# A change to a kernel

A Trainium2 kernel in raw Bass. Each change is traced through the code before it is run; then its result is given, and at the end why.

## The inputs

The reference program's inputs, by name, type and shape:

~~~text
x: float32 [6250, 256]
src: int32 [100000]
dst: int32 [100000]
L0_gnn_W: float32 [256, 256]
L0_gnn_a_l: float32 [1, 4, 64]
L0_gnn_a_r: float32 [1, 4, 64]
L0_ffn_W_gat: float32 [256, 16]
L0_ffn_att_src: float32 [4, 4]
L0_ffn_att_dst: float32 [4, 4]
L0_ffn_b_gat: float32 [16]
L0_ffn_ln_gamma: float32 [16]
L0_ffn_ln_beta: float32 [16]
L0_ffn_W1: float32 [4, 256, 512]
L0_ffn_b1: float32 [4, 512]
L0_ffn_W2: float32 [4, 512, 256]
L0_ffn_b2: float32 [4, 256]
L0_ffn_edge_index: int32 [2, 131072]
~~~

## The kernel

This version passes the check below. Parts that the changes do not touch are left out, as marked.

~~~python
import numpy as np
from contextlib import ExitStack
import concourse.bass as bass
from concourse import mybir
from concourse.alu_op_type import AluOpType as ALU
F32 = mybir.dt.float32
F16 = mybir.dt.float16
BF16 = mybir.dt.bfloat16
I32 = mybir.dt.int32
F32R = mybir.dt.float32r
ACT = mybir.ActivationFunctionType
AX_X = mybir.AxisListType.X
P = 128
# ... lines 14 to 36 left out
    def wait(self, value=None):
        self.eng.wait_ge(self.sem, self.base + self.n if value is None else value)
    def enter(self, r, per_round):
        self.before, self.per_round = self.base + self.n, per_round
# ... lines 41 to 74 left out
def pairs(buf, offset, dims):
# ... lines 76 to 82 left out
    turn, up, down, first, second = [], [], [], 0, da
# ... lines 84 to 86 left out
        first, second = da, 0
# ... lines 88 to 100 left out
        self.rows = max(p for p in range(1, P + 1) if edges % p == 0 and edges // p <= SLOTS)
# ... lines 102 to 108 left out
        self.half = sb("half", [P, SLOTS // 2])
# ... lines 110 to 115 left out
        rows = dram.rearrange("(p j) -> p j", p=self.rows)
        for lo, hi in self.parts:
# ... lines 118 to 143 left out
    def short_levels(self, v, levels, after=None):
# ... lines 145 to 213 left out
        for at in range(8):
# ... lines 215 to 239 left out
        T = n_tiles
        self.J, self.T = J, T
# ... lines 242 to 250 left out
        T = n_tiles
        self.T, self.psum = T, psum
# ... lines 253 to 257 left out
        self.first, self.last = sb("first", [P, T + 1]), sb("last", [P, T])
# ... lines 259 to 268 left out
class Ranks:
    def __init__(self, sems, q, tag, tiles, J, edges, c, iota, ps_many=None, ps_next=None):
        def sem(name):
            return sems.new(f"{tag}_{name}")
        self.t, self.q, self.J, self.H, self.edges, self.c, self.iota = tiles, q, J, J // 2, edges, c, iota
# ... lines 274 to 279 left out
        q, t, T, c = self.q, self.t, self.t.T, self.c
        q.eng = v
        tile = c["iota16"][:, 0:T]
# ... lines 283 to 308 left out
    def rows(self, pe, at, first, i):
        t, H = self.t, self.H
        past = t.past[:, bass.ds(at + i, 1), :].rearrange("p o q -> p (o q)")
        for half in range(2):
            pe.wait_ge(self.s_used, first * 2 + (2 * i + half + 1))
            pe.matmul(self.ps[half], past, t.parts[:, 0, half * H:(half + 1) * H], start=True, stop=False)
            pe.matmul(self.ps[half], past, t.parts[:, 1, half * H:(half + 1) * H], start=False, stop=True)\
                .then_inc(self.s_rows, 1)
    def below(self, v, at, first, i):
        t, H = self.t, self.H
        for half in range(2):
            v.wait_ge(self.s_rows, first * 2 + (2 * i + half + 1))
            v.tensor_scalar(t.less[:, half, 0:H], self.ps[half], t.node[:, bass.ds(at + i, 1)], 0.0, ALU.is_lt, ALU.add,
                            accum_out=t.n[:, bass.ds(at + i, 1), half]).then_inc(self.s_used, 1)
# ... lines 323 to 327 left out
    def nexts(self, pe, part, lo, hi):
        t = self.t
        pe.wait_ge(self.s_first, part + 1)
        pe.matmul(self.ps_next[:, lo:hi], t.shift[:, :], t.first[:, lo:hi], start=True, stop=False)
        pe.matmul(self.ps_next[:, lo:hi], t.corner[:, :], t.first[:, lo + 1:hi + 1], start=False, stop=True)\
            .then_inc(self.s_next, 1)
    def end_rows(self, pe):
        pe.wait_ge(self.s_used, 2 * self.t.T + 2)
        self.count_past(pe)
# ... lines 337 to 343 left out
        t, q, at = self.t, self.q, slice(lo, hi)
# ... lines 345 to 353 left out
    def positions(self, v, part, lo, hi, start_idx):
        t, q, at = self.t, self.q, slice(lo, hi)
        q.eng = v
        v.wait_ge(self.s_next, part + 1)
        q.step(v.tensor_tensor(t.count[:, at], self.ps_next[:, at], t.first[:, at], ALU.subtract))
        q.step(v.tensor_scalar(t.last[:, at], self.ps_next[:, at], 1.0, 0.0, ALU.subtract, ALU.max))
        q.wait()
        q.step(v.tensor_scalar(t.none[:, at], t.count[:, at], 0.0, float(NOWHERE), ALU.is_equal, ALU.mult))
        q.wait()
        q.step(v.tensor_tensor(t.spare_t[:, at], t.first[:, at], t.none[:, at], ALU.add))
        q.wait()
        q.step(v.tensor_copy(start_idx[:, at], t.spare_t[:, at]))
        q.wait()
class Runs:
# ... lines 368 to 376 left out
        self.ranks = Ranks(sems, q, tag, tiles, index.J, order.rows * order.cols, c, iota)
    def load_prior(self, a):
        a.wait_ge(self.s_sorted, self.sorted)
        for lo, hi in EVENLY:
# ... lines 381 to 428 left out
    def begin_positions(self, v):
        self.ranks.bases(v)
        self.ranks.firsts(v, 0, self.ranks.t.T)
    def positions(self, v):
        x, t, q = self.index, self.ranks.t, self.q
        self.ranks.positions(v, 0, 0, t.T, x.start_idx)
        q.step(v.tensor_tensor(t.last[:, :], t.last[:, :], t.none[:, :], ALU.add))
        q.wait()
        q.step(v.tensor_scalar(x.end_idx[:, :], t.last[:, :], float(P * x.J), None, ALU.min))
        q.wait()
# ... lines 439 to 463 left out
        g.indirect_dma_start(self.starts, bass.IndirectOffsetOnAxis(ap=self.runs.start_idx[:, t:t + 1], axis=0),
                             self.own[:, t, :], None, bounds_check=P * self.J - 1, oob_is_err=False)\
# ... lines 466 to 488 left out
class Attend:
    RING = 3
    def __init__(self, nc, top, q, ctx, tag, runs, own_edge, carry, table, D, unit, picked):
# ... lines 492 to 495 left out
        J, U, W = runs.J, unit, D + 2 * HEADS
        assert J % U == 0
        self.runs, self.own_edge, self.table, self.D, self.U, self.W, self.J = runs, own_edge, table, D, U, W, J
        self.units, self.F, self.picked = J // U, D // HEADS, picked
        self.sums = nc.dram_tensor(f"{tag}_sums", [P * J + 1, W], F32, kind="Internal").ap()
        self.nothing, self.s_nothing, self.s_blank = sb("nothing", [1, W]), sem("nothing"), sem("nothing_made")
        self.carry = carry
        self.ring = [sb(f"ring{i}", [P, U, W]) for i in range(self.RING)]
# ... lines 504 to 508 left out
        self.s_stored = [sem(f"stored{i}") for i in range(self.RING)]
        self.q, self.s_drop, self.s_exp, self.s_scanned = q, sem("drop"), sem("exp"), sem("scanned")
    def gpsimd(self, g):
        U, TW = self.U, self.D + HEADS
# ... lines 513 to 520 left out
    def sync(self, sp):
        U, rows = self.U, P * self.J
        sums = self.sums[0:rows, :].rearrange("(p j) w -> p j w", p=P)
# ... lines 524 to 541 left out
    def scores(self, v, u):
        U, D, F, W, runs, q = self.U, self.D, self.F, self.W, self.runs, self.q
        rows, z = self.ring[u % self.RING], u % self.RING
        high, prior = self.high[u % 2], self.high[1 - u % 2]
        new = runs.newrun[:, u * U:(u + 1) * U]
        v.wait_ge(self.s_rows[z], 16 * sum(U - self.picked[i] for i in range(z, u + 1, self.RING)))
        raw = self.drop[:, 0, :, :]
        q.step(v.tensor_tensor(raw, self.own_edge[:, :, u * U:(u + 1) * U],
                               rows[:, :, D:D + HEADS].rearrange("p u h -> p h u"), ALU.add))
        q.step(v.tensor_copy(high[:, :, 0], prior[:, :, U]))
        q.wait()
        q.step(v.scalar_tensor_tensor(out=self.score, in0=raw, scalar=SLOPE, in1=raw, op0=ALU.mult, op1=ALU.max))
        q.wait()
        for h in range(HEADS):
            q.step(v.tensor_tensor_scan(high[:, h, 1:U + 1], new, self.score[:, h, :], prior[:, h, U:U + 1],
                                        ALU.add, ALU.max))
        q.wait()
        q.step(v.tensor_tensor(self.drop[:, 1, :, :], high[:, :, 0:U],
                               new.unsqueeze(1).to_broadcast([P, HEADS, U]), ALU.add))
        q.step(v.tensor_tensor(self.drop[:, 0, :, :], self.score[:, :, :], high[:, :, 1:U + 1], ALU.subtract))
        q.wait()
        q.step(v.tensor_tensor(self.drop[:, 1, :, :], self.drop[:, 1, :, :], high[:, :, 1:U + 1], ALU.subtract))
        q.wait()
        v.sem_inc(self.s_drop, 1)
        q.step(v.tensor_copy(rows[:, :, D + HEADS:W], high[:, :, 1:U + 1].rearrange("p h u -> p u h")))
    def weigh(self, v, u):
        self.weigh_first(v, u)
        self.weigh_second(v, u)
    def weigh_first(self, v, u):
        U, D, F, q = self.U, self.D, self.F, self.q
        rows = self.ring[u % self.RING]
# ... lines 573 to 588 left out
        rows, decay = self.ring[u % self.RING], self.factor[:, 1, :, :]
# ... lines 590 to 593 left out
        q, rows = self.q, self.ring[u % self.RING]
# ... lines 595 to 599 left out
    def exponents(self, a, u):
        a.wait_ge(self.s_drop, u + 1)
        a.activation(self.factor[:, :, :, :], self.drop[:, :, :, :], ACT.Exp).then_inc(self.s_exp, 1)
class Pick:
    COLS, SPAN, BANKS, ROUND = 4, 25, 2, 40
    SLOTS = ROUND // 2
    FEW, MANY, PAIRS, LATE = 16, 20, 6, 12
# ... lines 607 to 611 left out
        self.units, self.U, self.D, self.T = runs.J // unit, unit, D, runs.T
        self.q, self.runs, self.rows, self.att_dram, self.c = q, runs, rows, att_dram, c
# ... lines 614 to 617 left out
        self.G, S = -(-self.T // self.SPAN), self.SPAN
        assert self.n == self.chunks * self.COLS and self.n % self.ROUND == self.LATE and self.n // self.ROUND == 7
        self.lane, self.att, self.first = kept[:, 0:self.G], kept[:, self.G:self.G + D], sb("first", [P, self.ROUND], F16)
# ... lines 621 to 623 left out
        self.s_att, self.s_code, self.s_turned, self.s_codes = sem("att"), sem("code"), sem("turned"), sem("codes")
# ... lines 625 to 629 left out
        n, S, D = self.n, self.SPAN, self.D
# ... lines 631 to 636 left out
    def codes_vector(self, v):
        q, n, U, D, S, G = self.q, self.n, self.U, self.D, self.SPAN, self.G
# ... lines 639 to 644 left out
        both, pairs = self.FEW + self.MANY, self.PAIRS
        for to, shift, mask in ((whole, LANE_BITS, (1 << (COL_BITS - LANE_BITS)) - 1), (node, 0, P - 1)):
            paired = to[:, 0:pairs * both].rearrange("p (u k) -> p u k", k=both)
            last = n - self.counts[-1]
            rest = to[:, pairs * both:last].rearrange("p (u k) -> p u k", k=self.FEW)
# ... lines 650 to 672 left out
    def table_vector(self, v, spare):
        q, T, D, S, G = self.q, self.T, self.D, self.SPAN, self.G
# ... lines 675 to 679 left out
        rest = spare[:, 0:size].rearrange("p (g d s) -> p g d s", g=G, s=S)
# ... lines 681 to 708 left out
        for i, (lo, hi, rows) in enumerate(((0, 4, self.ROUND), (4, 7, self.ROUND), (7, 8, self.LATE))):
# ... lines 710 to 718 left out
    def tensor(self, pe, r, slot):
        G, per = self.G, self.ROUND // self.COLS
        i, half = divmod(slot, 2)
# ... lines 722 to 729 left out
        S, G, D = self.SPAN, self.G, self.D
# ... lines 731 to 740 left out
        first = s + s // 4
        return range(first, first + 1 + (s % 4 == 3))
    def take(self, v, slot):
        S, D = self.SPAN, self.D
        tiles = self.c["iota16"][:, 0:S].unsqueeze(1).to_broadcast([P, D, S])
# ... lines 746 to 753 left out
        chunk, half = divmod(slot, 2)
        u, first, many, i = self.chunk[chunk]
        rows = att.ring[u % att.RING]
        if half == 0 and chunk + 1 < self.chunks:
            self.hots(v, chunk + 1)
        at = first + i * self.COLS + 2 * half
# ... lines 760 to 774 left out
class Collect:
    SPACE = (3 + 4 * HEADS) * P
    def __init__(self, nc, top, q, ctx, tag, runs, att, acc, c, space, psum=None, stored=(), patches=None, mended=None):
# ... lines 778 to 783 left out
        self.runs, self.att, self.acc, self.c, self.stored = runs, att, acc, c, stored
        self.patches, self.mended = patches, mended
        W = att.W
# ... lines 787 to 797 left out
        self.s_sum, self.s_tail, self.s_two, self.s_scale = sem("sum"), sem("tail"), sem("two"), sem("scale")
# ... lines 799 to 801 left out
    def bring_tails(self, g):
        runs, att = self.runs, self.att
        limit = att.sums.shape[0] - 1
        for s_stored, value in self.stored:
            g.wait_ge(s_stored, value)
        g.wait_ge(self.s_blank, 1)
        g.indirect_dma_start(self.tail[:, :], None, att.sums,
                             bass.IndirectOffsetOnAxis(ap=runs.fix_idx[:, 0:1], axis=0),
                             bounds_check=limit, oob_is_err=False).then_inc(self.s_tail, 16)
    def patch(self, g):
        g.wait_ge(self.s_fixed, 1)
        g.indirect_dma_start(self.patches, bass.IndirectOffsetOnAxis(ap=self.runs.patch_idx[:, 0:1], axis=0),
                             self.part[:, :], None, bounds_check=self.patches.shape[0] - 1, oob_is_err=False)\
# ... lines 815 to 818 left out
        for s_mended, (lo, hi) in zip(self.s_mended, ((0, BATCH), (BATCH, self.runs.T))):
# ... lines 820 to 827 left out
        att, runs, c, D, q = self.att, self.runs, self.c, self.att.D, self.q
# ... lines 829 to 840 left out
        att, runs, c, D, F, W = self.att, self.runs, self.c, self.att.D, self.att.F, self.att.W
# ... lines 842 to 897 left out
        att, c, D, F = self.att, self.c, self.att.D, self.att.F
# ... lines 899 to 917 left out
        T, D = runs.T, att.D
# ... lines 919 to 924 left out
        self.pairs = [(i, min(i + 2, BATCH)) for i in range(0, BATCH, 2)]
# ... lines 926 to 935 left out
        do(v.tensor_scalar(self.key_t[:, :], c["iota16"][:, 0:runs.T], -float(P), self.key[:, 0:1], ALU.mult, ALU.add))
    def hots(self, v, g):
        at = slice(g * BATCH, (g + 1) * BATCH)
        v.tensor_tensor(self.hot[:, at, :], self.c["iota16"][:, :].unsqueeze(1).to_broadcast([P, BATCH, P]),
                        self.key_t[:, at].unsqueeze(2).to_broadcast([P, BATCH, P]), ALU.is_equal).then_inc(self.s_hot, 1)
# ... lines 941 to 957 left out
        (lo, hi), D = self.pairs[b], self.att.D
# ... lines 959 to 961 left out
        (lo, hi), D = self.pairs[b], self.att.D
# ... lines 963 to 972 left out
        T, D, DIM = n_tiles, w_dram.shape[1], x_dram.shape[1]
        K = DIM // P
        self.T, self.D, self.DIM, self.K, self.N, self.batches = T, D, DIM, K, x_dram.shape[0], T // BATCH
# ... lines 976 to 1004 left out
        q, D, K = self.q, self.D, self.K
# ... lines 1006 to 1060 left out
class First(Normalise):
# ... lines 1062 to 1075 left out
    def store(self, sp):
        for g in range(self.batches):
            at = slice(g * BATCH, (g + 1) * BATCH)
            sp.wait_ge(self.s_rows, (g + 1) * BATCH)
            sp.dma_start(self.table.rearrange("(t p) d -> p t d", p=P)[:, at, :], self.rows[:, g % 2, :, 0:self.D + HEADS])\
                .then_inc(self.s_tab[g % 2], 16)
        sp.wait_ge(self.s_kept, self.batches)
        sp.dma_start(self.own_table.rearrange("(t p) h -> p t h", p=P), self.own[:, :, :]).then_inc(self.s_own, 16)
        for z in range(2):
            sp.wait_ge(self.s_tab[z], 16 * len(range(z, self.batches, 2)))
        sp.wait_ge(self.s_own, 16)
# ... lines 1087 to 1173 left out
class Middle(Normalise):
    EARLY = 4
# ... lines 1176 to 1184 left out
    def store(self, sp, ffn):
        TW = self.D + HEADS
        def kept(g):
            at = slice(g * BATCH, (g + 1) * BATCH)
            sp.wait_ge(self.s_rows, g + 1)
            sp.dma_start(self.table.rearrange("(t p) d -> p t d", p=P)[:, at, :], self.rows[:, at, 0:TW]).then_inc(self.s_tab, 16)
            sp.dma_start(self.own_table.rearrange("(t p) h -> p t h", p=P)[:, at, :], self.rows[:, at, TW:TW + HEADS])\
                .then_inc(self.s_tab, 16)
        for g in range(self.batches):
            at = slice(g * BATCH, (g + 1) * BATCH)
            sp.wait_ge(self.s_added, g + 1)
            sp.dma_start(self.x_mid[:, at, :], self.x[:, at, :]).then_inc(self.s_early if g < self.EARLY else self.s_mid, 16)
            if g:
                kept(g - 1)
            if g == 5:
                sp.wait_ge(self.s_early, 16 * self.EARLY)
                ffn.load_first(sp)
        kept(self.batches - 1)
        sp.wait_ge(self.s_mid, 16 * (self.batches - self.EARLY))
        ffn.load_second(sp)
        sp.wait_ge(self.s_tab, 32 * self.batches)
    def vector(self, v):
        q, D1, F = self.q, self.col.att.D, self.col.att.F
        q.eng = v
        for g in range(self.batches):
# ... lines 1210 to 1216 left out
            sums = self.acc[:, at, 0:D1].rearrange("p t (h f) -> p t h f", h=HEADS)
# ... lines 1218 to 1230 left out
    def scalar(self, a):
        K, TW = self.K, self.D + HEADS
# ... lines 1233 to 1294 left out
class Experts:
# ... lines 1296 to 1298 left out
    def __init__(self, nc, ctx, xnT, w1_dram, b1_dram, w2_dram, b2_dram, n_tiles):
# ... lines 1300 to 1310 left out
        self.products = nc.dram_tensor("products", [self.rounds, P, E, self.BT, DIM], F32, kind="Internal").ap()
# ... lines 1312 to 1404 left out
    def store(self, a, r, n):
        e, j = divmod(n % self.STEPS, self.FT)
        if j % 2:
            (lo, hi), s_kept = self.HALVES[j // 2], self.s_kept[j // 2]
            a.wait_ge(self.s_prod, r * self.STEPS + (n + 3))
            a.dma_start(self.products[bass.ds(r + n // self.STEPS, 1), :, e, lo:hi, :].rearrange("o p t d -> (o p) t d"),
                        self.prod[:, lo:hi, :]).then_inc(s_kept, 16)
# ... lines 1412 to 1429 left out
class Mix:
# ... lines 1431 to 1434 left out
    def __init__(self, nc, ctx, gates, ffn, x, space, x_dram, out_dram, ident, banks, diagonals):
# ... lines 1436 to 1440 left out
        def sem(name):
            return ctx.enter_context(nc.semaphore(f"mix_{name}"))
# ... lines 1443 to 1496 left out
    def tensor(self, pe):
        E, DIM = self.E, self.DIM
# ... lines 1499 to 1525 left out
    def store(self, a, i):
        if i == self.BY_VECTOR:
            a.wait_ge(self.s_weighed, self.E * BATCH)
        else:
            a.wait_ge(self.s_v, self.added[i])
        self.put(a, i * BATCH, (i + 1) * BATCH)
# ... lines 1532 to 1540 left out
    def weigh(self, v, half):
        i, (lo, hi) = self.BY_VECTOR, self.HALVES[half]
        z, first = i % self.R, self.E * lo
        v.wait_ge(self.s_x[i], 16)
        self.brought(v, i, half)
        for e in range(self.E):
            for k in range(lo, hi):
                t = i * BATCH + k
                if e:
                    v.wait_ge(self.s_weighed, first + (e - 1) * (hi - lo) + (k - lo) + 1)
                v.scalar_tensor_tensor(out=self.x[:, t, :], in0=self.ring[z][:, k, e, :], scalar=self.gate[:, t, e:e + 1],
                                       in1=self.x[:, t, :], op0=ALU.mult, op1=ALU.add).then_inc(self.s_weighed, 1)
# ... lines 1553 to 1565 left out
SHORT_ROUNDS, TURNING = 1, 4
GROUPS = 3
WIDE = 33
CHAINS = GROUPS * WIDE
UNIT_STEPS = 31
class ChainIndex:
    def __init__(self, nc, ctx, tag, edges, n_tiles, kept):
        def sb(name, s, dt=F32):
            return ctx.enter_context(nc.sbuf_tensor(f"{tag}_{name}", s, dt))
# ... lines 1575 to 1583 left out
class ChainRuns:
    SPLIT = (0, 96), (96, CHAINS)
    def __init__(self, nc, sems, q, ctx, tag, index, edges, flat, tiles, att, own, own_table, starts, c):
# ... lines 1587 to 1604 left out
        self.div = [ctx.enter_context(nc.sbuf_tensor(f"{tag}_div{i}", [P, x.T], F32)) for i in range(4)]
# ... lines 1606 to 1624 left out
    def fill(self, sp):
        x = self.index
        sp.wait_ge(self.s_new, 1)
        for by_group, by_chain in (x.newrun, self.newrun), (x.endrun, self.endrun):
            for g in range(GROUPS):
                sp.dma_start(by_group[:, g, :], by_chain[g * WIDE:(g + 1) * WIDE, :]).then_inc(self.s_runs, 16)
        sp.wait_ge(self.s_index, 1)
        sp.dma_start(x.next_row[0:CHAINS - 1, :], x.first_row[1:CHAINS, :]).then_inc(self.s_following, 16)
# ... lines 1633 to 1645 left out
    def places(self, g):
        g.iota(self.place.rearrange("p (k l) -> p k l", k=self.index.steps), [[0, self.index.steps], [1, LIVE]], base=0,
               channel_multiplier=0, allow_small_or_imprecise_dtypes=True).then_inc(self.s_place, 1)
        g.wait_ge(self.s_col, 1)
# ... lines 1650 to 1660 left out
    def vector(self, v):
        x, q, c, ranks = self.index, self.q, self.c, self.ranks
        M, K = x.M, x.steps
# ... lines 1664 to 1733 left out
        whole, rest, quotient, step = [t[0:CHAINS, 0:1] for t in self.div]
# ... lines 1735 to 1776 left out
    def tensor(self, pe):
        ranks = self.ranks
# ... lines 1779 to 1792 left out
class ChainAttend:
    SUB, NSUB = 11, 3
    EARLY, LATE = range(0, 2), range(2, 3)
    def __init__(self, nc, top, q, ctx, tag, index, carry, table, D, c):
        def sb(name, s, dt=F32):
            return ctx.enter_context(nc.sbuf_tensor(f"{tag}_{name}", s, dt))
# ... lines 1799 to 1804 left out
        self.sums = nc.dram_tensor(f"{tag}_sums", [x.rows + 1, W], F32, kind="Internal").ap()
# ... lines 1806 to 1820 left out
        self.psS = [ctx.enter_context(nc.psum_tensor(f"{tag}_psS{i}", [P, 2, 512], F32)) for i in range(2)]
        self.pairs = [(a, min(a + 2, self.SUB)) for a in range(0, self.SUB, 2)]
        self.s_rows = [sem(f"rows{z}") for z in range(GROUPS)]
        self.s_stored = [[sem(f"stored{z}_{b}") for b in range(self.NSUB)] for z in range(GROUPS)]
# ... lines 1825 to 1827 left out
        self.s_exp, self.s_back, self.s_iota, self.s_msg = sem("exp"), sem("back"), sem("iota"), sem("msg")
        self.s_sum, self.s_out, self.s_carry = sem("sum"), sem("out"), sem("carry_in")
        self.s_pad_pe, self.s_pad_pool = sem("pad_pe"), sem("pad_pool")
    def gather_first(self, g, z):
        for k in range(WIDE):
            if k % self.SUB == 0:
                g.wait_ge(self.s_stored[z][k // self.SUB], 16)
                g.sem_inc(self.s_pad_pool, 1)
            at = z * WIDE + k
            g.indirect_dma_start(self.ring[z][:, k, 0:self.TW], None, self.table,
                                 bass.IndirectOffsetOnAxis(ap=self.index.col[:, at:at + 1], axis=0)).then_inc(self.s_rows[z], 16)
    def gather(self, g, n, z):
        g.wait_ge(self.s_idx, n(GROUPS, z + 1 - GROUPS))
        g.sem_inc(self.s_pad_pool, 1)
        g.wait_ge(self.s_stored[z][0], n(16, 16))
        g.sem_inc(self.s_pad_pool, 1)
        for k in range(WIDE):
            if k and k % self.SUB == 0:
                g.wait_ge(self.s_stored[z][k // self.SUB], n(16, 16))
                g.sem_inc(self.s_pad_pool, 1)
            g.indirect_dma_start(self.ring[z][:, k, 0:self.TW], None, self.table,
                                 bass.IndirectOffsetOnAxis(ap=self.idx[:, z, k:k + 1], axis=0)).then_inc(self.s_rows[z], 16)
    def sync(self, sp, own_units):
        x, K, TW = self.index, self.index.steps, self.TW
        sums = self.sums[0:x.rows, :].rearrange("(l c) w -> l c w", l=P)
        sp.wait_ge(self.s_blank, 2)
        sp.dma_start(self.sums[x.rows:x.rows + 1, :], self.nothing[:, :]).then_inc(self.s_nothing, 16)
        SUB, NP, blocks = self.SUB, len(self.pairs), self.NSUB
        per = blocks * NP + 1
        for z in range(GROUPS):
            sp.dma_start(self.own[z][:, :, :].rearrange("p l h -> p (l h)"), own_units[0, z, :, :]).then_inc(self.s_own[z], 16)
        def bring_tail(r, z):
            sp.wait_ge(self.s_rows[z], r * (16 * WIDE) + 16 * WIDE)
            for b in range(blocks):
                sp.wait_ge(self.s_stored[z][b], r * 16 + 16)
# ... lines 1863 to 1874 stand in the diff
                    .then_inc(self.s_own[z], 16)
            else:
                sp.dma_start(self.carry[z * WIDE:(z + 1) * WIDE, :],
                             self.ring[z][LIVE - 1:LIVE, :, :]).then_inc(self.s_carry, 16)
        def unit(r, z, begun, more):
            if begun:
                bring_tail(r, z)
            if z:
                finish(r, 0, z - 1, more)
            elif begun:
                finish(r, -1, GROUPS - 1, True)
            for b in range(blocks - 1):
                store(r, 0, z, b)
        for z in range(GROUPS):
            unit(0, z, False, True)
        with sp.Fori(1, K - 1) as r:
            for z in range(GROUPS):
                unit(r, z, True, True)
        for z in range(GROUPS):
            unit(K - 1, z, True, False)
# ... lines 1895 to 1901 stand in the diff
    def begin_tensor(self, pe):
        pe.sem_inc(self.s_sum, self.NSUB * len(self.pairs))
    def bring_scores(self, pe, n, z):
        rows, D, ident = self.ring[z], self.D, self.c["ident"]
        pe.wait_ge(self.s_rows[z], n(16 * WIDE, 16 * WIDE))
        pe.wait_ge(self.s_taken, n(GROUPS, z + 1))
        pe.sem_inc(self.s_pad_pe, 1)
        for h in range(HEADS):
            last = pe.transpose(self.psE[0:WIDE, h, 0:LIVE], rows[0:LIVE, :, D + h], ident[0:LIVE, 0:LIVE])
        last.then_inc(self.s_e, 1)
    def turn_weights(self, pe, n, z):
        ident = self.c["ident"]
        pe.wait_ge(self.s_exp, n(GROUPS, z + 1))
        pe.sem_inc(self.s_pad_pe, 1)
        for k in range(2 * HEADS):
            last = pe.transpose(self.psW[:, k * WIDE:(k + 1) * WIDE], self.both[:, k, :], ident[0:WIDE, 0:WIDE])
        last.then_inc(self.s_back, 1)
    def add_runs(self, pe, n, z, blocks):
        rows, TW, NP = self.ring[z], self.TW, len(self.pairs)
        per = self.NSUB * NP
        for b in blocks:
            pe.wait_ge(self.s_msg, n(GROUPS * self.NSUB, z * self.NSUB + b + 1))
            for i, (lo, hi) in enumerate(self.pairs):
                at = (z * self.NSUB + b) * NP + i
                pe.wait_ge(self.s_out, n(GROUPS * (per + 1), at + 2 + (at - 2) // per))
                for k in range(lo, hi):
                    last = pe.matmul(self.psS[at % 2][:, k - lo, 0:TW], self.hot[:, b, k, :],
                                     rows[:, b * self.SUB + k, 0:TW], start=True, stop=True)
                last.then_inc(self.s_sum, 1)
    def begin_scalar(self, a):
# ... lines 1932 to 1951 stand in the diff
        for z in range(GROUPS - 1):
            for stored in self.s_stored[z]:
                v.sem_inc(stored, 16)
    def begin_vector(self, v):
# ... lines 1956 to 1958 left out
            v.sem_inc(self.s_tail[z], 16)
        q.step(v.memset(self.held[:, :, :], -BIG))
        q.step(v.memset(self.carry[:, :], 0.0))
        q.step(v.memset(self.both[:, :, :], 0.0))
# ... lines 1963 to 1977 stand in the diff
            return bass.AP(ap.tensor, ap.offset + LIVE - 1, [list(ap.ap[0]), [-1, LIVE]])
        new = x.newrun[:, z, bass.ds(n(LIVE, 0), LIVE)]
        v.wait_ge(self.s_own[z], n(16, 16))
        v.wait_ge(self.s_e, n(GROUPS, z + 1))
        raw = self.drop[:, :, 0:LIVE]
        q.step(v.tensor_tensor(raw, self.own[z][:, :, :].rearrange("p l h -> p h l"), self.score, ALU.add))
        q.step(v.tensor_copy(self.ends[:, :], x.endrun[:, z, bass.ds(n(LIVE, 0), LIVE)]))
        v.tensor_copy(self.idx[:, z, :], x.col[:, bass.ds(n(CHAINS, CHAINS + z * WIDE), WIDE)]).then_inc(self.s_idx, 1)
# ... lines 1986 to 1996 left out
        q.step(v.tensor_tensor(self.held[:, z, :], self.held[:, z, :],
                               new[:, 0:1].to_broadcast([WIDE, HEADS]), ALU.add))
        q.wait()
        q.step(v.tensor_tensor(self.drop[:, :, 0:LIVE], self.score, self.both[:, HEADS:2 * HEADS, 0:LIVE],
# ... lines 2001 to 2007 stand in the diff
        v.sem_inc(self.s_drop, 1)
    def weigh_rows(self, v, n, z):
        D, F, TW, SUB, q = self.D, self.F, self.TW, self.SUB, self.q
        rows = self.ring[z]
        per = self.NSUB * len(self.pairs)
        v.wait_ge(self.s_out, n(GROUPS * (per + 1), z * (per + 1) + 3))
        v.wait_ge(self.s_tail[z], n(16, 16))
        for b in range(self.NSUB):
            for lo, hi in ((0, 4), (4, 8), (8, SUB)):
                lo, hi = b * SUB + lo, b * SUB + hi
                part = rows[:, lo:hi, 0:D].rearrange("p u (h f) -> p u h f", h=HEADS)
                q.step(v.tensor_tensor(part, part, self.weight[:, lo:hi, :].unsqueeze(3)
                                       .to_broadcast([P, hi - lo, HEADS, F]), ALU.mult))
            lo, hi = b * SUB, (b + 1) * SUB
            q.step(v.tensor_tensor(rows[:, lo:hi, D:TW], rows[:, lo:hi, D:TW], self.weight[:, lo:hi, :], ALU.mult))
            q.wait()
            v.sem_inc(self.s_msg, 1)
def counter(r, first):
    return lambda per, more: r * per + (first * per + more)
def constants(nc, ctx):
    def sb(name, s, dt=F32):
        return ctx.enter_context(nc.sbuf_tensor(f"const_{name}", s, dt))
# ... lines 2030 to 2032 left out
def make_constants(g, c, s_made):
# ... lines 2034 to 2038 left out
    g.iota(c["iota16"][:, :], [[1, P]], base=0, channel_multiplier=0, allow_small_or_imprecise_dtypes=True).then_inc(s_made, 1)
    g.iota(c["part_id"][:, :], [[0, 1]], base=0, channel_multiplier=1, allow_small_or_imprecise_dtypes=True).then_inc(s_made, 1)
class Gates:
    def __init__(self, nc, ctx, acc, self_rows, own, col, bias_dram, gamma_dram, beta_dram, E, parts, space):
        T, W = acc.shape[1], HEADS * E
        def sb(name, s, dt=F32):
            return ctx.enter_context(nc.sbuf_tensor(f"gate_{name}", s, dt))
        def sem(name):
            return ctx.enter_context(nc.semaphore(f"gate_{name}"))
# ... lines 2048 to 2103 left out
    def find_mended(self, v, rest):
        at = slice(BATCH, self.there.shape[1]) if rest else slice(0, BATCH)
        v.wait_ge(self.s_mended[rest], 16)
        self.q.step(v.tensor_scalar(self.there[:, at].unsqueeze(2), self.mended[:, at, self.W:self.W + 1], 0.0, None, ALU.is_gt))
        self.q.wait()
    def vector(self, v, part):
# ... lines 2110 to 2114 left out
        scores, rank, weight, gate = [t[:, at, :] for t in (self.scores, self.rank, self.weight, self.gate)]
# ... lines 2116 to 2178 left out
def gnn_moe_kernel(nc, x_dram, src, dst, W, a_l, a_r, W_gat, att_src, att_dst, b_gat, ln_gamma, ln_beta, W1, b1, W2,
                   b2, edge_index, out_dram):
    N, DIM = x_dram.shape
# ... lines 2182 to 2190 left out
    with ExitStack() as ctx:
        def sb(name, s, dt=F32, where=ctx):
            return where.enter_context(nc.sbuf_tensor(name, s, dt))
# ... lines 2194 to 2278 left out
        with ExitStack() as stage:
            att = ChainAttend(nc, sems, q, stage, "at1", chains, carry1, table1, D1, c)
            found2 = Runs(sems, q, "e2", runs, order2, tiles, c, att.iota)
            found = ChainRuns(nc, sems, q, stage, "e1", chains, E1, flat, tiles, att, own, own_table1, starts1, c)
            rest = chains.steps - SHORT_ROUNDS - TURNING
            ahead, per_round, at_last = 1, 20, 8
            shares = [range(0, 8), range(8, 14), range(0), range(14, per_round), range(0), range(0)]
            found_last = ahead + per_round * (rest - 1)
            assert 2 * TURNING == LONG and found_last + at_last == T
            n_last = counter(0, chains.steps - 1)
            n0 = counter(0, 0)
            with nc.Block() as block:
# ... lines 2291 to 2308 left out
                def _(pe):
                    found.tensor(pe)
                    att.begin_tensor(pe)
                    def weights(n, z):
                        att.bring_scores(pe, n, z)
                        if z:
                            att.add_runs(pe, n, z - 1, att.LATE)
                        att.turn_weights(pe, n, z)
                    def products(n, z):
                        att.add_runs(pe, n, z, att.EARLY)
                        if z == GROUPS - 1:
                            att.add_runs(pe, n, z, att.LATE)
# ... lines 2321 to 2336 left out
                    for i in range(ahead):
                        found2.ranks.rows(pe, 0, 0, i)
                    with pe.Fori(0, rest - 1) as r:
                        n = counter(r, SHORT_ROUNDS + TURNING)
                        for z in range(GROUPS):
                            weights(n, z)
                            for i in shares[2 * z]:
                                found2.ranks.rows(pe, r * per_round + ahead, r * per_round + ahead, i)
# ... lines 2345 to 2359 stand in the diff
                    for z in range(GROUPS):
                        att.weigh(a, n0, z)
                        att.take_sums(a, n0, z)
                    with a.Fori(0, TURNING) as r:
                        n = counter(r, SHORT_ROUNDS)
                        order2.copy_over(a, r * 2)
                        att.weigh(a, n, 0)
                        order2.copy_back(a, r * 2)
                        att.take_sums(a, n, 0)
                        order2.copy_over(a, r * 2 + 1)
                        att.weigh(a, n, 1)
                        att.take_sums(a, n, 1)
                        order2.copy_back(a, r * 2 + 1)
# ... lines 2373 to 2383 stand in the diff
                    found.vector(v)
                    order2.codes(v)
                    found.fill_runs(v)
                    att.begin_vector(v)
                    v.wait_ge(found.s_runs, 16 * 2 * GROUPS)
                    v.wait_ge(found.s_units, 16 * GROUPS)
                    for z, levels in enumerate((range(1, 6), range(6, 8), range(8, SHORT + 1))):
                        att.one_hots(v, n0, z, ChainAttend.EARLY)
# ... lines 2392 to 2412 left out
                    with v.Fori(0, rest - 1) as r:
                        n = counter(r, SHORT_ROUNDS + TURNING)
                        q.enter(r, GROUPS * UNIT_STEPS)
                        for z in range(GROUPS):
                            att.one_hots(v, n, z, ChainAttend.EARLY)
                            att.scores(v, n, z)
                            for i in shares[2 * z]:
                                found2.ranks.below(v, r * per_round + ahead, r * per_round + ahead, i)
                            att.weigh_rows(v, n, z)
# ... lines 2422 to 2438 stand in the diff
        with ExitStack() as second:
            rows2 = sb("rows2", [P, T, TW2 + HEADS], where=second)
            acc2 = sb("acc2", [P, T, TW2 + HEADS], where=second)
            xnT = sb("xnT", [P, DIM // P, T * P], where=second)
            spread = Spread(nc, sems, q, second, "at2", runs, rows2[:, :, TW2:TW2 + HEADS], own_table2, TW2 + HEADS)
            with ExitStack() as stage:
                with ExitStack() as first:
                    acc1 = sb("acc1", [P, T, TW1 + HEADS], where=first)
                    join = Join(nc, sems, q, first, "co1", chains, att, acc1, c, xnT[:, 0, :], xnT[:, 1, :])
                    mid = Middle(nc, sems, q, first, c, join, x_dram, x1, W_gat, att_dst, att_src, xnT, rows2, table2, own_table2)
# ... lines 2449 to 2478 left out
                with nc.Block() as block:
                    @block.sync
                    def _(sp):
# ... lines 2482 to 2484 left out
                        mid.store(sp, ffn)
                        gates.load(sp)
                        spread.sync(sp)
                        att.sync(sp)
                        mix.second(sp, ffn, pick.s_done)
                        att.all_stored(sp)
# ... lines 2491 to 2501 stand in the diff
                                for t in range((b - behind) * BATCH, (b - behind + 1) * BATCH):
                                    spread.set_starts(g, t)
                        g.wait_ge(mid.s_tab, 32 * mid.batches)
                        spread.first_rows(g)
                        att.gpsimd(g)
                        col.bring_tails(g)
# ... lines 2508 to 2513 left out
                    def _(v):
# ... lines 2515 to 2525 left out
                        v.wait_ge(mid.s_mid, 16 * (mid.batches - mid.EARLY))
# ... lines 2527 to 2574 left out
                    def _(a):
# ... lines 2576 to 2581 left out
                        a.wait_ge(mid.s_early, 16 * mid.EARLY)
# ... lines 2583 to 2650 left out
~~~

## The check

Each version is built for the chip and then run in the instruction-level simulator with its race detector on. The run must end, and the outputs must be finite and agree with the reference within bounds. A version can fail by a data race, a semaphore race, a deadlock, NaN or inf, wrong values, a read of memory that it has not written, or a refusal by the build. The simulator fills memory that was never written with NaN and refuses most reads of bytes that still belong to an earlier tile.

## Change 1, to the kernel above

~~~diff
--- before.py
+++ after.py
@@ -1863,12 +1863,16 @@
             sp.dma_start(self.ring[z][LIVE:P, :, 0:TW],
                          sums[LIVE - 1:LIVE, bass.ds(r * CHAINS + (z * WIDE - CHAINS), WIDE), 0:TW])\
                 .then_inc(self.s_tail[z], 16)
-        def store(r, first, z, b):
-            sp.wait_ge(self.s_out, r * (GROUPS * per) + ((first * GROUPS + z) * per + 1 + (b + 1) * NP + 2))
-            sp.dma_start(sums[:, bass.ds(r * CHAINS + (first * CHAINS + z * WIDE + b * SUB), SUB), :],
-                         self.ring[z][:, b * SUB:(b + 1) * SUB, :]).then_inc(self.s_stored[z][b], 16)
+        def store(r, first, z, b, lo=0, hi=NP):
+            sp.wait_ge(self.s_out, r * (GROUPS * per) + ((first * GROUPS + z) * per + 1 + b * NP + hi + 2))
+            lo, hi = b * SUB + self.pairs[lo][0], b * SUB + self.pairs[hi - 1][1]
+            sp.dma_start(sums[:, bass.ds(r * CHAINS + (first * CHAINS + z * WIDE + lo), hi - lo), :],
+                         self.ring[z][:, lo:hi, :]).then_inc(self.s_stored[z][b], 16)
         def finish(r, first, z, more):
-            store(r, first, z, blocks - 1)
+            last = not more and z == GROUPS - 1
+            if last:
+                store(r, first, z, blocks - 1, 0, NP - 3)
+            store(r, first, z, blocks - 1, NP - 3 if last else 0)
             if more:
                 sp.dma_start(self.own[z][:, :, :].rearrange("p l h -> p (l h)"),
                              own_units[bass.ds(r + (first + 1), 1), z, :, :].rearrange("o i n -> (o i) n"))\
@@ -1895,7 +1899,7 @@
         finish(K - 1, 0, GROUPS - 1, False)
         for z in range(GROUPS):
             for b in range(blocks):
-                sp.wait_ge(self.s_stored[z][b], 16 * (K + 1))
+                sp.wait_ge(self.s_stored[z][b], 16 * (K + 2 if (z, b) == (GROUPS - 1, blocks - 1) else K + 1))
             sp.wait_ge(self.s_tail[z], 16 * K)
         sp.wait_ge(self.s_carry, 16 * GROUPS)
         sp.wait_ge(self.s_nothing, 16)
@@ -1932,20 +1936,28 @@
         a.sem_inc(self.s_out, 2)
         a.activation(self.iota, self.c["iota16"][:, :], ACT.Copy).then_inc(self.s_iota, 1)
     def weigh(self, a, n, z):
-        TW, W = self.TW, self.W
+        self.exponents(a, n, z)
+        self.keep_highest(a, n, z)
+    def exponents(self, a, n, z):
         a.wait_ge(self.s_drop, n(GROUPS, z + 1))
         a.activation(self.both[:, 0:HEADS, :], self.drop[:, :, :], ACT.Exp).then_inc(self.s_exp, 1)
+    def keep_highest(self, a, n, z):
+        TW, W = self.TW, self.W
         a.wait_ge(self.s_back, n(GROUPS, z + 1))
         a.activation(self.ring[z][:, :, TW:W], self.highest, ACT.Copy).then_inc(self.s_out, 1)
+    def places(self, lo, hi):
+        return [(b, i) for b in range(lo, hi) for i in range(len(self.pairs))]
     def take_sums(self, a, n, z):
+        self.take_places(a, n, z, self.places(0, self.NSUB))
+    def take_places(self, a, n, z, places):
         rows, TW, NP = self.ring[z], self.TW, len(self.pairs)
         per = self.NSUB * NP
-        for b in range(self.NSUB):
-            for i, (lo, hi) in enumerate(self.pairs):
-                at = (z * self.NSUB + b) * NP + i
-                a.wait_ge(self.s_sum, n(GROUPS * per, at + 1 + per))
-                a.activation(rows[:, b * self.SUB + lo:b * self.SUB + hi, 0:TW], self.psS[at % 2][:, 0:hi - lo, 0:TW],
-                             ACT.Copy).then_inc(self.s_out, 1)
+        for b, i in places:
+            lo, hi = self.pairs[i]
+            at = (z * self.NSUB + b) * NP + i
+            a.wait_ge(self.s_sum, n(GROUPS * per, at + 1 + per))
+            a.activation(rows[:, b * self.SUB + lo:b * self.SUB + hi, 0:TW], self.psS[at % 2][:, 0:hi - lo, 0:TW],
+                         ACT.Copy).then_inc(self.s_out, 1)
     def free_slots(self, v):
         v.memset(self.nothing[:, 0:self.TW], 0.0).then_inc(self.s_blank, 1)
         v.memset(self.nothing[:, self.TW:self.W], -BIG).then_inc(self.s_blank, 1)
@@ -1963,15 +1975,15 @@
         q.wait()
         v.sem_inc(self.s_taken, 1)
         v.wait_ge(self.s_iota, 1)
-    def one_hots(self, v, n, z, blocks):
+    def one_hots(self, v, n, z, blocks, iota=None):
         x, SUB, NP, q = self.index, self.SUB, len(self.pairs), self.q
         for b in blocks:
             v.wait_ge(self.s_sum, n(GROUPS * self.NSUB * NP, (z * self.NSUB + b + 1) * NP))
             q.step(v.tensor_tensor(self.hot[:, b, :, :],
                                    x.end_lane[:, bass.ds(n(CHAINS, z * WIDE + b * SUB), SUB)].unsqueeze(2)
                                    .to_broadcast([P, SUB, P]),
-                                   self.iota.unsqueeze(1).to_broadcast([P, SUB, P]), ALU.is_equal))
-    def scores(self, v, n, z):
+                                   (self.iota if iota is None else iota).unsqueeze(1).to_broadcast([P, SUB, P]), ALU.is_equal))
+    def scores(self, v, n, z, blocks=LATE):
         x, D, TW, q = self.index, self.D, self.TW, self.q
         rows = self.ring[z]
         def backwards(ap):
@@ -2001,7 +2013,7 @@
                                ALU.subtract))
         q.step(v.tensor_tensor(self.drop[:, :, LIVE], self.held[:, z, :], self.both[:, HEADS:2 * HEADS, 0],
                                ALU.subtract))
-        self.one_hots(v, n, z, self.LATE)
+        self.one_hots(v, n, z, blocks)
         q.wait()
         q.step(v.tensor_copy(self.held[:, z, :], self.high[:, :, LIVE - 1]))
         v.sem_inc(self.s_taken, 1)
@@ -2345,15 +2357,18 @@
                             products(n, z)
                             for i in shares[2 * z + 1]:
                                 found2.ranks.rows(pe, r * per_round + ahead, r * per_round + ahead, i)
-                    for z in range(GROUPS):
-                        weights(n_last, z)
-                        if z == 0:
-                            for i in range(at_last):
-                                found2.ranks.rows(pe, found_last, found_last, i)
-                            found2.ranks.end_rows(pe)
-                        products(n_last, z)
-                        if z == 0:
-                            found2.ranks.nexts(pe, 0, 0, T)
+                    weights(n_last, 0)
+                    for i in range(at_last):
+                        found2.ranks.rows(pe, found_last, found_last, i)
+                    found2.ranks.end_rows(pe)
+                    products(n_last, 0)
+                    found2.ranks.nexts(pe, 0, 0, T)
+                    weights(n_last, 1)
+                    att.add_runs(pe, n_last, 1, range(0, 1))
+                    att.bring_scores(pe, n_last, 2)
+                    att.add_runs(pe, n_last, 1, range(1, att.NSUB))
+                    att.turn_weights(pe, n_last, 2)
+                    att.add_runs(pe, n_last, 2, range(0, att.NSUB))
                 @block.scalar
                 def _(a):
                     att.begin_scalar(a)
@@ -2373,11 +2388,20 @@
                         att.weigh(a, n, 2)
                         att.take_sums(a, n, 2)
                     found2.load_prior(a)
-                    with a.Fori(0, rest) as r:
+                    with a.Fori(0, rest - 1) as r:
                         n = counter(r, SHORT_ROUNDS + TURNING)
                         for z in range(GROUPS):
                             att.weigh(a, n, z)
                             att.take_sums(a, n, z)
+                    att.weigh(a, n_last, 0)
+                    att.take_sums(a, n_last, 0)
+                    att.weigh(a, n_last, 1)
+                    half = att.places(0, att.NSUB)[:-3]
+                    att.take_places(a, n_last, 1, half)
+                    att.exponents(a, n_last, 2)
+                    att.take_places(a, n_last, 1, att.places(0, att.NSUB)[len(half):])
+                    att.keep_highest(a, n_last, 2)
+                    att.take_sums(a, n_last, 2)
                 @block.vector
                 def _(v):
                     att.free_slots(v)
@@ -2422,17 +2446,19 @@
                             for i in shares[2 * z + 1]:
                                 found2.ranks.below(v, r * per_round + ahead, r * per_round + ahead, i)
                         q.leave(rest - 1)
-                    for z in range(GROUPS):
-                        att.one_hots(v, n_last, z, ChainAttend.EARLY)
-                        att.scores(v, n_last, z)
-                        if z == 0:
-                            for i in range(at_last):
-                                found2.ranks.below(v, found_last, found_last, i)
-                        if z == 1:
-                            found2.positions(v)
-                        att.weigh_rows(v, n_last, z)
-                        if z == 0:
-                            found2.begin_positions(v)
+                    att.one_hots(v, n_last, 0, ChainAttend.EARLY)
+                    att.scores(v, n_last, 0)
+                    for i in range(at_last):
+                        found2.ranks.below(v, found_last, found_last, i)
+                    att.weigh_rows(v, n_last, 0)
+                    found2.begin_positions(v)
+                    att.one_hots(v, n_last, 1, ChainAttend.EARLY)
+                    att.scores(v, n_last, 1)
+                    found2.positions(v)
+                    att.weigh_rows(v, n_last, 1)
+                    att.scores(v, n_last, 2, ())
+                    att.one_hots(v, n_last, 2, range(att.NSUB), c["iota16"][:, :])
+                    att.weigh_rows(v, n_last, 2)
         early.close()
         sems.clear()
         x1 = nc.dram_tensor("x_mid", [P, T, DIM], F32, kind="Internal").ap()
@@ -2491,11 +2517,12 @@
                         mix.sync(sp, col.s_mended)
                     @block.gpsimd
                     def _(g):
-                        join.bring_tails(g)
                         behind = 4
                         for b in range(mid.batches + behind):
                             if b < mid.batches:
                                 for t in range(b * BATCH, (b + 1) * BATCH):
+                                    if t == 2:
+                                        join.bring_tails(g)
                                     join.bring(g, t)
                             if b >= behind:
                                 g.wait_ge(mid.s_rows, b - behind + 1)
~~~

### Trace

1. Hunks in order.
- `store` gains `lo`/`hi`, and `finish` splits the last store (z=2, b=2). This touches `s_out`, `s_stored[2][2]`, `sums` and `ring[2]`.
- The final wait on `s_stored[2][2]` becomes `16 * (K + 2)`.
- ACT `weigh` splits into `exponents` and `keep_highest`; `take_sums` becomes `take_places`.
- `one_hots` gains `iota`, and `scores` gains `blocks`.
- PE's last round puts `bring_scores(2)` after block 0 of unit 1.
- ACT's last round leaves its loop, with `exponents(2)` moved before the last three places of unit 1.
- Vector's last round moves all `one_hots` of unit 2 behind `scores(2)`, reading `c["iota16"]`.
- `join.bring_tails(g)` moves from before the loop to before `join.bring(g, 2)`.

2. Store arithmetic. SUB=11 gives pairs (0,2),(2,4),(4,6),(6,8),(8,10),(10,11), so NP=6 and sync's `per` is 19. With `hi`=NP, `1 + b * NP + hi + 2` equals the old `1 + (b + 1) * NP + 2`. The split store waits for 38+1+12+3+2 = 56 in the last round. `s_out` starts at 2 from `a.sem_inc(self.s_out, 2)`. Units 0 and 1 add 38, `keep_highest(2)` adds 1, and the places of blocks 0, 1 and three pairs of block 2 add 15, so the sum is 56. The rows are 22..28, then 28..33. Together they cover the block, and the places still being written lie from row 28 on.

3. Does `finish` split at any other time? `last = not more and z == GROUPS - 1` is plain Python. `finish(r, -1, GROUPS - 1, True)` has `more` true, and `unit(K - 1, ...)` finishes units 0 and 1 with z below 2. Only `finish(K - 1, 0, GROUPS - 1, False)` splits. The carry DMA follows the second store's wait, which is the full count, 59 in the round.

4. Can the two stores confuse a wait on `s_stored[2][2]`? The Trainium skill, on DMA engines, warns that two DMAs in flight sharing one semaphore can fill an intermediate value early. The printed earlier waiters are `gather` and `bring_tail(K-1, 2)` at `r * 16 + 16` = 16K, and the latter precedes both stores on sync. After them only the final wait remains, at the complete total: the old K+1 plus one more DMA is K+2. No intermediate value is awaited.

5. ACT order of `s_out`. In the old form unit 1 gave +1 and 18 places, then unit 2 gave +1. In the new form there is +1, 15 places, `exponents(2)` (which increments `s_exp` only), 3 places, then `keep_highest(2)` +1. The order of `s_out` increments is unchanged, so the count formulas in `add_runs`, `weigh_rows` and `store` hold. The loop runs `rest - 1` trips and `n_last` has first K-1 = SHORT_ROUNDS+TURNING+rest-1, so no round is lost or doubled.

6. Could the new order deadlock? ACT stands at `exponents(2)` having taken places 18..32. It needs `s_drop` from `scores(2)`, which needs `s_e` from `bring_scores(2)`. On PE that comes after block 0 of unit 1, places 18..23. The last of those needs place 21 taken, which is among ACT's first fifteen. `bring_scores(2)` also needs `s_taken` 3 in the round: one from `begin_vector`, and one each from `scores(0)` and `scores(1)`. So it proceeds.

7. The tail of the cycle: PE place 35 waits for `at + 2 + (at - 2) // per` = 37+1 = 38, meaning place 33 is taken, which ACT does after `exponents(2)`. Does Vector reach `s_drop` without place 35? `scores(2, ())` runs `one_hots` over no blocks, so the wait of 54 on `s_sum` is not inside it. `s_drop` is raised at its end; only then does `one_hots(2)` wait for 42, 48 and 54. ACT resumes, takes 33, PE issues 35, ACT takes 34 and 35, PE turns weights, and `s_back` releases `keep_highest(2)`. Vector's `weigh_rows(2)` waits for 2*19+3 = 41, exactly that increment. With the old LATE argument there would have been a circle; the empty tuple cuts it.

8. Buffers crossed by the early exponent. `both[0:HEADS]` is overwritten by `exponents(2)`, last read by `turn_weights(1)`. `keep_highest(1)` earlier on ACT waited on `s_back`, so those transposes are complete. `both[HEADS:]` and `drop` are rewritten by `scores(2)`, after `weigh_rows(1)` waited on `s_out` from `keep_highest(1)`, which itself follows `exponents(1)` and `s_back`.

9. `psW` and bank conflicts. `turn_weights(2)` writes `psW` after `s_exp`, hence after `s_drop`. `weigh_rows(1)` ended with `q.wait()` before `scores(2)`, so Vector's weight reads are finished, and ACT's read of `highest` for unit 1 is earlier on its strict FIFO queue, with places between that waited on later work. Vector now builds hots while PE may turn weights. `self.iota` is written once by ACT; its bank is in left-out lines. Whether it shares `psW`'s bank does not matter for unit 2, since `c["iota16"][:, :]` is passed and is written by `g.iota`, so it is in SBUF.

10. `bring_scores(2)` now may overlap Vector's weight reads for blocks 1 and 2 of unit 1, where earlier it could overlap block 2 only. Is that a `psE`/`psW` collision? The banks are not printed. The code's old order, with `EARLY` = 0, 1 before `bring_scores`, had no wait on block 2's message, so the same pair of accesses was already unordered there in a version that passed the race detector. That is evidence for separate banks. `positions` reads `ps_next` before `weigh_rows(1)`, and `bring_scores(2)` stands behind `s_msg` of block 0, hence after `positions`. `psE` itself is protected by `s_taken`.

11. `hot`: `one_hots(2, b)` rewrites block b after `s_sum` reaches 42, 48, 54, i.e. unit 1's block b is multiplied (18 initial plus 24, 30, 36). The `q.wait()` in `weigh_rows(2)` precedes the first `s_msg`, so `add_runs(2)` reads finished hots. The iota operand is [P, P] broadcast to [P, 11, P]; both inputs are SBUF starting at partition 0. Its values were already read by ACT before `s_iota`, which Vector awaited.

12. Names. `blocks=LATE` is a default evaluated in the class body after `LATE`, and `NP` exists before `def store`. `places` belongs to `ChainRuns` too, a different class. No printed caller is broken.

13. `join.bring_tails`: `t == 2` is met exactly once for any batch size as b counts up. The bodies of Join's `bring` and of Vector's first waits are left out. A circle would need `bring(0)` or `bring(1)` to wait on something Vector does after the tail arrives; nothing printed shows that, and the tail's own DMA semaphore `s_tail` is separate in `Collect`.

14. Weighing: the counts, the dependency chain and the reuse of `both`, `hot` and `ring` all close. The riskiest new access is PE's `turn_weights(2)` beside Vector's hots, closed by `att.one_hots(v, n_last, 2, range(att.NSUB), c["iota16"][:, :])`; the riskiest wait is closed by `att.scores(v, n_last, 2, ())`. What remains open is the unseen bank layout and Join's `bring`. The forecast is a pass.

Verdict before the run: it passes the check (chance of passing: 83 in 100).

### Result

The version passed the check. It also gave the right result on a Trainium2 chip.

## Why change 1 passed

A near version failed with a data race:

~~~text
PsumBankConflict: PSUM bank conflict (core 0): PE WRITE(at1_psW) and the earlier DVE READ(at1_psW) both use PSUM bank 3, partitions 0-31, and nothing orders them: the earlier instruction is DVE instruction #1931 and engine PE is only synchronized with DVE instructions through #1928.
Prior Instruction I-8912 : DVE TensorTensor wait:S[at1_sum]>=426 out=[dt.float32@at1_hot_set+1408:[[4224, 128], [1, 1408]]] in=[dt.float16@e1_end_lane_set+770:[[792, 128], [1, 11], [0, 128]], dt.float32@at1_psW_set+264:[[512, 128], [0, 11], [1, 128]]] op=AluOpType.is_equal  update:S[vector_steps]++1
[cut]
~~~

From that version to this one:

~~~diff
--- before.py
+++ after.py
@@ -1976,5 +1976,5 @@
         v.sem_inc(self.s_taken, 1)
         v.wait_ge(self.s_iota, 1)
-    def one_hots(self, v, n, z, blocks):
+    def one_hots(self, v, n, z, blocks, iota=None):
         x, SUB, NP, q = self.index, self.SUB, len(self.pairs), self.q
         for b in blocks:
@@ -1983,5 +1983,5 @@
                                    x.end_lane[:, bass.ds(n(CHAINS, z * WIDE + b * SUB), SUB)].unsqueeze(2)
                                    .to_broadcast([P, SUB, P]),
-                                   self.iota.unsqueeze(1).to_broadcast([P, SUB, P]), ALU.is_equal))
+                                   (self.iota if iota is None else iota).unsqueeze(1).to_broadcast([P, SUB, P]), ALU.is_equal))
     def scores(self, v, n, z, blocks=LATE):
         x, D, TW, q = self.index, self.D, self.TW, self.q
@@ -2458,5 +2458,5 @@
                     att.weigh_rows(v, n_last, 1)
                     att.scores(v, n_last, 2, ())
-                    att.one_hots(v, n_last, 2, range(att.NSUB))
+                    att.one_hots(v, n_last, 2, range(att.NSUB), c["iota16"][:, :])
                     att.weigh_rows(v, n_last, 2)
         early.close()
~~~

The easiest break was Vector's hots for the last unit. In the old order the early blocks preceded `scores(2)`, and the late block stood inside it before `v.sem_inc(self.s_drop, 1)`. `turn_weights(2)` waits on `s_exp`, which ACT raises after `s_drop`, and the `q.wait()` in `scores(2)` stood between the hots and that increment, so every read of `self.iota` was ordered before PE wrote `psW`. The change moves all three blocks behind that increment, where nothing holds PE back.

The near version's message shows what that costs. `self.iota` is a slice of `at1_psW`, read at `at1_psW_set+264`, in the bank PE writes. The wait `S[at1_sum]>=426` is 54 × 7 + 48: block 1 of unit 2 in the last round. PE was synchronized with Vector only through #1928, the read is #1931.

The rule is in the message and on the Trainium skill's PSUM page: two engines on one bank and quadrant must be ordered, even at disjoint columns. This version passes `c["iota16"][:, :]`, which GpSimd's `g.iota` writes, so it lies in SBUF.

Moving `exponents(2)` forward also needs `att.scores(v, n_last, 2, ())`. A late block there would wait for 54 on `s_sum`, hence for place 35, which needs place 33 taken by ACT behind `exponents(2)` (not run).

The trace in hindsight. The forecast was right. Steps 9 and 14 decided it: they name `turn_weights(2)` beside Vector's hots and the line with `c["iota16"][:, :]`. Step 7 closes the other large risk, the circle through place 35.

The recount agrees: 56 and 59 for the split store, 38 for place 35, 41 for `weigh_rows(2)`, 42, 48 and 54 for the hots.

Step 9 left the bank of `self.iota` open; the near version's message places it in `at1_psW`, bank 3. Step 10 inferred separate banks for `psE` and `psW` from the passing kernel, and step 13 rested on Join's left-out `bring`. The pass shows no conflict or hang in this run from either, though the layout and `bring` remain unprinted.

To carry over. When a read is moved past the semaphore increment that released another engine, find the memory, bank and quadrant of every operand, constants included: a constant kept in a PSUM bank and quadrant that PE writes needs that order even at disjoint columns.
